# A change to a kernel

A Trainium2 kernel in raw Bass. Each change is traced through the code before it is run; then its result is given, and at the end why.

## The inputs

From the reference program:

~~~python
kernel_name = 'mk_conv_seq_d1_conv_nhwc256_f00ea6'
~~~

The reference program's inputs, by name, type and shape:

~~~text
x: float32 [16, 64, 64, 256]
L0_conv_qkv_w: float32 [256, 768]
L0_conv_qkv_b: float32 [768]
L0_conv_proj_w: float32 [256, 256]
L0_conv_proj_b: float32 [256]
L0_conv_n1_w: float32 [256]
L0_conv_n1_b: float32 [256]
L0_conv_n2_w: float32 [256]
L0_conv_n2_b: float32 [256]
L0_conv_mlp_w1: float32 [256, 512]
L0_conv_mlp_b1: float32 [512]
L0_conv_mlp_w2: float32 [512, 256]
L0_conv_mlp_b2: float32 [256]
~~~

## The kernel

This version passes the check below. Parts that the changes do not touch are left out, as marked.

~~~python
from contextlib import ExitStack
import numpy as np
import concourse.bass as bass
from concourse import mybir
ALU = mybir.AluOpType
ACT = mybir.ActivationFunctionType
F32 = mybir.dt.float32
F16 = mybir.dt.float16
BF16 = mybir.dt.bfloat16
U32 = mybir.dt.uint32
AX = mybir.AxisListType
P = 128
IMAGES, SIDE, C = 16, 64, 256
HEADS = 8
HD = C // HEADS
HID = 2 * C
G = C // P
HPG = HEADS // G
PAIRS = HEADS // 2
TS = 8
WIN = TS + 2
NK = WIN * WIN
NQ = TS * TS
TILES = SIDE // TS
SLOTS = TILES // 2
BPI = SIDE // TS
BANDS = IMAGES * BPI
TOK = TS * SIDE
BLOCKS = TOK // P
PITCH = SIDE + 2
HALF = TOK // 2
VW = 2 * HD + 1
VROW = PAIRS * VW
MT = HID // P
WS = 16.0
INV = 1.0 / WS
PS = 4.0
MASK0 = 3 * HD
KPAD = P - NK
KROW = HEADS * TILES * NK + KPAD
MASKED_Q, MASKED_K = -32768.0, 32768.0
SIGN, MAGNITUDE = 0x80000000, 0x7FFFFFFF
PAD_ROWS = SIDE + 1
V_ROWS = PAD_ROWS + IMAGES * SIDE * SIDE + PAD_ROWS
XT = 5
N_LOADS = 12 + 2 * PAIRS
N_ZERO = 7
V_BV, V_ALL = 8, 22
Q_DMAS, K_DMAS, V_DMAS = 3 * HPG + 1, 3 * HPG, 2
B_S, B_ST, B_AV = 3, 5, 7
SETUP_QK, SETUP_V, SETUP_1, SETUP_P = 3, 4, 6, 7
TURN_BANK = [1, 0]
K_BANK = [1, 2]
PROJ_BANK = [0, 1]
V_BANK = [0, 1]
Q_BANK = [2, 0]
OUT_BANK = [0, 2]
IN_BANK = [2, 0, 1, 2]
def bfloat16_bits(a):
    return (np.ascontiguousarray(a, np.float32).view(np.uint32) >> 16).astype(np.uint16)
def constants():
    ident = np.eye(P, dtype=np.float32)
    marks = np.zeros((2 * WIN, WIN, WIN), np.float16)
    for r in range(WIN):
        marks[r, r, :] = MASKED_K
        marks[WIN + r, :, r] = MASKED_K
    query = np.zeros((BPI, 2 * WIN, HEADS, TILES, TS, TS), np.float16)
    for b in range(BPI):
        for q in range(TS):
            first = min(max(TS * b + q - 1, 0), SIDE - 3)
            for r in range(WIN):
                if not first <= TS * b - 1 + r < first + 3:
                    query[b, r, :, :, q, :] = MASKED_Q
    for c in range(TILES):
        for q in range(TS):
            first = min(max(TS * c + q - 1, 0), SIDE - 3)
            for r in range(WIN):
                if not first <= TS * c - 1 + r < first + 3:
                    query[:, WIN + r, :, c, :, q] = MASKED_Q
    return {
        "ident": ident,
        "minus_ident": bfloat16_bits(-np.eye(P)),
# ... lines 83 to 85 left out
def build(nc, x, qkv_w, qkv_b, proj_w, proj_b, n1_w, n1_b, n2_w, n2_b, mlp_w1, mlp_b1, mlp_w2, mlp_b2,
          ident_c, minus_ident_c, key_marks_c, query_mask_c, out):
    v_rows = nc.dram_tensor("v_rows", (V_ROWS, 2 * VROW), F16).ap()
    with ExitStack() as ctx:
        def sb(name, shape, dt):
            return ctx.enter_context(nc.sbuf_tensor(name, shape, dt))
        def sem(name):
            return ctx.enter_context(nc.semaphore(name))
        ps = ctx.enter_context(nc.psum_tensor("ps", [P, 8, 512], F32))
# ... lines 95 to 98 left out
        w1_hi, w1_lo = sb("w1_hi", [P, G, HID], F16), sb("w1_lo", [P, G, HID], F16)
        w2_hi, w2_lo = sb("w2_hi", [P, MT, C], F16), sb("w2_lo", [P, MT, C], F16)
        n1w, n1b = sb("n1w", [P, G], F32), sb("n1b", [P, G], F32)
        n2w, n2b = sb("n2w", [P, G], F32), sb("n2b", [P, G], F32)
        bv_in, bv = sb("bv_in", [P, 2], F32), sb("bv", [P, 2], F32)
        b1_in, b1 = sb("b1_in", [P, MT], F32), sb("b1", [P, MT], F32)
        bqk_in, bqk = sb("bqk_in", [P, 2 * G], F32), sb("bqk", [P, 2 * G], F32)
        bp_in, bp = sb("bp_in", [P, G], F32), sb("bp", [P, G], F32)
        b2 = sb("b2", [P, G], F32)
        xT = [sb(f"xT{i}", [P, G, TOK], F32) for i in range(XT)]
        a_hi, a_lo = sb("a_hi", [P, G, TOK], F16), sb("a_lo", [P, G, TOK], F16)
        k_nat = sb("k_nat", [P, 2, G, TS, PITCH], F16)
        k_win = [sb(f"k_win{i}", [P, 2, G, TILES, NK], F16) for i in range(2)]
        keys = sb("keys", [P, 2, KROW], F16)
        q_nat = [sb(f"q_nat{i}", [P, 2, G, TILES, NQ], F16) for i in range(2)]
        queries = [sb(f"queries{i}", [P, HPG, G, TILES, NQ], F16) for i in range(2)]
        v_nat = sb("v_nat", [P, 2, BLOCKS * PAIRS, VW], F16)
        v_win = [sb(f"v_win{i}", [NK, TILES, 2, PAIRS, VW], F16) for i in range(2)]
        prob = [sb(f"prob{i}", [P, 512], F32) for i in range(2)]
        p_hi = [sb(f"p_hi{i}", [P, 512], F16) for i in range(2)]
        p_lo = [sb(f"p_lo{i}", [P, 512], F16) for i in range(2)]
        maxima = [sb(f"maxima{i}", [P, 2, PAIRS], BF16) for i in range(2)]
        recip = [sb(f"recip{i}", [P, PAIRS, 1], F32) for i in range(2)]
        o_norm = sb("o_norm", [P, TILES, PAIRS, HD], F32)
        o_hi = [sb(f"o_hi{i}", [P, 2, TOK], F16) for i in range(2)]
        o_lo = [sb(f"o_lo{i}", [P, 2, TOK], F16) for i in range(2)]
        ln1_s, ln1_u = sb("ln1_s", [P, G * TOK], F32), sb("ln1_u", [P, G * TOK], F32)
        ln2_s, ln2_u = sb("ln2_s", [P, G * TOK], F32), sb("ln2_u", [P, G * TOK], F32)
        h = [sb(f"h{i}", [P, G, TOK], F32) for i in range(2)]
        b_hi, b_lo = sb("b_hi", [P, G, TOK], F16), sb("b_lo", [P, G, TOK], F16)
        g32 = sb("g32", [P, MT, TOK], F32)
        g_hi, g_lo = sb("g_hi", [P, MT, TOK], F16), sb("g_lo", [P, MT, TOK], F16)
        y = [sb(f"y{i}", [P, TOK], F32) for i in range(G)]
        stage = keys[:].rearrange("p i k -> p (i k)").bitcast(F32)
        W_AT = {"qkv": (0, G, 3 * C), "proj": (G * 3 * C, 2, C), "w1": (G * 3 * C + 2 * C, G, HID),
                "w2": (G * 3 * C + 2 * C + G * HID, MT, C)}
        W_END = G * 3 * C + 2 * C + G * HID + MT * C
        def staged(name):
            at, n, m = W_AT[name]
            return stage[:, at:at + n * m]
        def staged3(name):
            at, n, m = W_AT[name]
            return staged(name).rearrange("p (n m) -> p n m", m=m)
        wqkv, wproj, w1, w2 = (staged3(n) for n in ("qkv", "proj", "w1", "w2"))
        wscaled = stage[:, W_END:W_END + G * 3 * C]
        ident_in, w_in, pads_in, marks_in, v_out = sem("ident_in"), sem("w_in"), sem("pads_in"), sem("marks_in"), sem("v_out")
        x_in = [sem(f"x_in{i}") for i in range(XT)]
        q_in = [sem("q_in0"), sem("q_in1")]
        k_in = [sem("k_in0"), sem("k_in1")]
        v_in = [sem("v_in0"), sem("v_in1")]
        y_out = [sem("y_out0"), sem("y_out1")]
        zeroed, setup_v, setup_pe, keys_zeroed = sem("zeroed"), sem("setup_v"), sem("setup_pe"), sem("keys_zeroed")
        pe_q, pe_k, pe_v, pe_proj, pe_m1, pe_m2 = (
            sem("pe_" + s) for s in ("q", "k", "v", "proj", "m1", "m2"))
        pe_s, pe_st, pe_av, pe_ot = (sem("pe_" + s) for s in ("s", "st", "av", "ot"))
        h_ready, hb_ready, abs1, abs2, sum1, sum2 = (sem("dve_" + s) for s in ("h", "hb", "abs1", "abs2", "sum1", "sum2"))
        asinh1, asinh2, y_ready = (sem("dve_" + s) for s in ("asinh1", "asinh2", "y"))
        q_lo_ready, k_lo_ready, v_lo_ready, o_lo_ready = (sem("dve_" + s) for s in ("q_lo", "k_lo", "v_lo", "o_lo"))
        max_ready = sem("dve_max")
        recip_ready, norm_ready = sem("dve_recip"), sem("dve_norm")
        sq1, ln1a, root1, log1, sq2, ln2a, root2, log2 = (
            sem("act_" + s) for s in ("sq1", "ln1a", "root1", "log1", "sq2", "ln2a", "root2", "log2"))
        q_hi_ready, k_hi_ready, v_hi_ready, o_hi_ready, gelu_ready, prob_ready, p_hi_ready = (
            sem("act_" + s) for s in ("q_hi", "k_hi", "v_hi", "o_hi", "gelu", "prob", "p_hi"))
        a_hi_ready, a_lo_ready, b_hi_ready, b_lo_ready, g_hi_ready, g_lo_ready, p_lo_ready = (
            sem("pool_" + s) for s in ("a_hi", "a_lo", "b_hi", "b_lo", "g_hi", "g_lo", "p_lo"))
        win_main = sem("act_win_main")
        win_bottom, win_top = sem("pool_win_bottom"), sem("pool_win_top")
        block = ctx.enter_context(nc.Block())
        def flat2(t):
            return t[:].rearrange("p g n -> p (g n)")
        def rows_of(ap):
            return ap.rearrange("p (i j) -> p i j", j=SIDE)
        def turned(o, half):
            return o[:, :, half * HALF:(half + 1) * HALF].rearrange("p e (c q) -> p c e q", q=NQ)
        def turn_bank(half):
            return ps[:, TURN_BANK[half], :].rearrange("p (c e q) -> p c e q", e=2, q=NQ)
        def key_window(par, head, c):
            at = (head * TILES + c) * NK
            return keys[0:MASK0 + 2 * WIN, par, at:at + P]
        def query_tile(par, head, c):
            return queries[par][0:MASK0 + 2 * WIN, head % HPG, head // HPG, c, :]
        def has(band):
            return not isinstance(band, int) or 0 <= band < BANDS
        def signals(t, per, n):
            return max(t * per + n, 0) if isinstance(t, int) else t * per + n
        def landed(band, dmas):
            return (band // 2) * (16 * dmas) + 16 * dmas if has(band) else 0
        def loaded(t):
            return 16 * (t // XT) + 16
        def run(step, first):
            for t in range(first, BANDS + 2):
                step(t, t % XT)
        @block.sync
        def _(sp):
            loads = [
                (minus_ident[:], minus_ident_c.bitcast(BF16)),
                (wqkv, qkv_w.rearrange("(g p) n -> p g n", p=P)),
                (w1, mlp_w1.rearrange("(g p) n -> p g n", p=P)),
                (w2, mlp_w2.rearrange("(m p) n -> p m n", p=P)),
                (n1w[:], n1_w.rearrange("(g p) -> p g", p=P)), (n1b[:], n1_b.rearrange("(g p) -> p g", p=P)),
                (n2w[:], n2_w.rearrange("(g p) -> p g", p=P)), (n2b[:], n2_b.rearrange("(g p) -> p g", p=P)),
                (b1_in[:], mlp_b1.rearrange("(m p) -> p m", p=P)),
                (bqk_in[:], qkv_b[0:2 * C].rearrange("(n p) -> p n", p=P)),
                (bp_in[:], proj_b.rearrange("(g p) -> p g", p=P)),
                (b2[:], mlp_b2.rearrange("(g p) -> p g", p=P)),
            ]
            wp = proj_w.rearrange("(p e d) n -> p d e n", p=PAIRS, e=2)
            bvp = qkv_b[2 * C:3 * C].rearrange("(p e d) -> p d e", p=PAIRS, e=2)
            for p in range(PAIRS):
                loads.append((wproj[HD * p:HD * p + HD], wp[p]))
                loads.append((bv_in[HD * p:HD * p + HD], bvp[p]))
            assert len(loads) == N_LOADS
            def load_x(t):
                sp.dma_start(xT[t % XT][:], x[t]).then_inc(x_in[t % XT], 16)
# ... lines 214 to 220 left out
            def place_queries(t, par, b):
                sp.wait_ge(q_lo_ready, signals(t, G, G))
                sp.wait_ge(pe_st, signals(t - 2, TILES, TILES))
                for part, lo in enumerate((0, 0, 1)):
                    for n in range(HPG):
                        sp.dma_start(queries[par][HD * part:HD * part + HD, n].rearrange("d g c q -> d (g c q)"),
                                     q_nat[par][HD * n:HD * n + HD, lo].rearrange("d g c q -> d (g c q)")
                                     ).then_inc(q_in[par], 16)
                sp.dma_start(queries[par][MASK0:MASK0 + 2 * WIN].rearrange("k n g c q -> k (n g c q)"),
                             query_mask_c[b]).then_inc(q_in[par], 16)
            def place_keys(t, par):
                sp.wait_ge(win_main, signals(t, 1, 1))
                if has(t + 1):
                    sp.wait_ge(win_bottom, signals(t, 1, 1))
                for part, lo in enumerate((0, 1, 0)):
                    for n in range(HPG):
                        to = keys[HD * part:HD * part + HD, par, 0:HEADS * TILES * NK].rearrange("d (g n k) -> d g n k", g=G, n=HPG)
                        sp.dma_start(to[:, :, n], k_win[par][HD * n:HD * n + HD, lo].rearrange("d g c k -> d g (c k)")
                                     ).then_inc(k_in[par], 16)
            def store_v(t):
                sp.wait_ge(v_lo_ready, signals(t, 2, 2))
                rows = v_rows[bass.ds(t * TOK + PAD_ROWS, TOK)]
                for lo in range(2):
                    sp.dma_start(rows[:, lo * VROW:(lo + 1) * VROW].rearrange("(k p) w -> p k w", p=P),
                                 v_nat[:, lo].rearrange("p (k a) w -> p k (a w)", a=PAIRS)).then_inc(v_out, 16)
            def gather_v(t, par):
                sp.wait_ge(pe_av, signals(t - 2, TILES, TILES))
                sp.wait_ge(v_out, signals(t + 1, 16 * V_DMAS, 16 * V_DMAS if has(t + 1) else 0))
                rows = v_rows[bass.ds(t * TOK, 2 * PAD_ROWS + TOK)]
                for c in range(TILES):
                    window = bass.AP(rows.tensor, rows.offset + c * TS * 2 * VROW,
                                     [[SIDE * 2 * VROW, WIN], [2 * VROW, WIN], [1, 2 * VROW]])
                    sp.dma_start(v_win[par][:, c].rearrange("k l a w -> k (l a w)"), window).then_inc(v_in[par], 16)
            def store_y(t, n):
                sp.wait_ge(y_ready, signals(t, 2, n + 1))
                sp.dma_start(out[t][:, n], y[n][:]).then_inc(y_out[n], 16)
            sp.wait_ge(zeroed, N_ZERO)
# ... lines 258 to 266 left out
            def step(t, u):
                par = t % 2
                if has(t + 1):
                    place_queries(t + 1, 1 - par, (t + 1) % BPI)
                    place_keys(t + 1, 1 - par)
                if t >= 0 and has(t + 4):
                    if has(t - 1):
                        sp.wait_ge(h_ready, signals(t - 1, G, G))
                    load_x(t + 4)
                if has(t + 2):
                    store_v(t + 2)
                if has(t + 1):
                    gather_v(t + 1, 1 - par)
                if has(t - 2):
                    store_y(t - 2, 0)
                    store_y(t - 2, 1)
# ... lines 283 to 286 left out
        def _(pe):
            def mm(o, a, b, start=False, stop=False):
                return pe.matmul(o, a, b, start=start, stop=stop, skip_group_check=True)
            def three(o, a_parts, b_parts, start, stop):
                (ah, al), (bh, bl) = a_parts, b_parts
                mm(o, ah, bh, start=start)
                mm(o, ah, bl)
                return mm(o, al, bh, stop=stop)
            def k_product(t, g):
                if g == 0:
                    pe.wait_ge(a_lo_ready, signals(t, G, G))
                    if has(t - 3):
                        pe.wait_ge(o_lo_ready, signals(t - 3, 2, 1))
                    else:
                        pe.wait_ge(v_lo_ready, signals(t - 1, 2, 2))
                elif has(t - 5):
                    pe.wait_ge(y_ready, signals(t - 5, 2, 2))
                else:
                    pe.wait_ge(q_lo_ready, signals(t - 1, G, 1))
                k_matmuls(g)
            def k_matmuls(g):
                for kg in range(G):
                    s = three(ps[:, K_BANK[g], :], [w[:, kg, C + g * P:C + (g + 1) * P] for w in (wqkv_hi, wqkv_lo)],
                              [a[:, kg, :] for a in (a_hi, a_lo)], kg == 0, kg == G - 1)
                s.then_inc(pe_k, 1)
            def q_product(t, g):
                if g == 1:
                    pe.wait_ge(v_lo_ready, signals(t, 2, 1))
                elif has(t - 4):
                    pe.wait_ge(gelu_ready, signals(t - 4, MT, 4))
                else:
                    pe.wait_ge(k_lo_ready, signals(t, G, 2))
                q_matmuls(g)
            def q_matmuls(g):
                for kg in range(G):
                    tok = [a[:, kg, :].rearrange("p (i c j) -> p c i j", c=TILES, j=TS) for a in (a_hi, a_lo)]
                    s = three(ps[:, Q_BANK[g], :], [w[:, kg, g * P:(g + 1) * P] for w in (wqkv_hi, wqkv_lo)],
                              tok, kg == 0, kg == G - 1)
                s.then_inc(pe_q, 1)
            def v_product(t, n):
                if has(t - 4):
                    pe.wait_ge(gelu_ready, signals(t - 4, MT, 2 + n))
                elif has(t - 3):
                    pe.wait_ge(h_ready, signals(t - 3, G, 1 + n))
                elif n == 0:
                    pe.wait_ge(q_lo_ready, signals(t - 1, G, 2))
                else:
                    pe.wait_ge(k_lo_ready, signals(t, G, 1))
                v_matmuls(n)
            def v_matmuls(n):
                for k in range(2):
                    tok = slice((2 * n + k) * P, (2 * n + k + 1) * P)
                    o = ps[:, V_BANK[n], k * C:(k + 1) * C]
                    for kg in range(G):
                        s = three(o, [a[:, kg, tok] for a in (a_hi, a_lo)],
                                  [w[:, kg, 2 * C:3 * C] for w in (wqkv_hi, wqkv_lo)], k == 0 and kg == 0, kg == G - 1)
                s.then_inc(pe_v, 1)
            def turn(t, half):
                pe.wait_ge(norm_ready, signals(t, TILES, TILES // 2 * (half + 1)))
                if half == 0:
                    if has(t + 2):
                        pe.wait_ge(v_lo_ready, signals(t + 2, 2, 2))
                    else:
                        pe.wait_ge(gelu_ready, signals(t - 2, MT, 3))
                elif has(t - 2):
                    pe.wait_ge(y_ready, signals(t - 2, 2, 1))
                else:
                    pe.wait_ge(q_lo_ready, signals(t + 2, G, 2))
# ... lines 355 to 359 left out
            def projection(t, par, g):
                if g == 0:
                    pe.wait_ge(o_lo_ready, signals(t, 2, 2))
                elif has(t + 3):
                    pe.wait_ge(k_lo_ready, signals(t + 3, G, 1))
                for e in range(2):
                    tok = [o[par][:, e, :].rearrange("p (c i j) -> p i c j", c=TILES, j=TS) for o in (o_hi, o_lo)]
                    s = three(ps[:, PROJ_BANK[g], :], [w[:, e, g * P:(g + 1) * P] for w in (wproj_hi, wproj_lo)],
                              tok, e == 0, e == 1)
                s.then_inc(pe_proj, 1)
            def mlp_in(t, m):
                if m == 0:
                    if has(t + 4):
                        pe.wait_ge(k_lo_ready, signals(t + 4, G, 2))
                    else:
                        pe.wait_ge(y_ready, signals(t - 1, 2, 2))
                elif m == 3:
                    pe.wait_ge(gelu_ready, signals(t, MT, 1))
                elif has(t + 1):
                    pe.wait_ge(h_ready, signals(t + 1, G, m))
                elif m == 1:
                    pe.wait_ge(y_ready, signals(t - 1, 2, 1))
                else:
                    pe.wait_ge(gelu_ready, signals(t - 1, MT, 3))
                for g in range(G):
                    if m == 0:
# ... lines 386 to 389 left out
            def mlp_out(t, g):
                if g == 0 and has(t + 4):
                    pe.wait_ge(q_lo_ready, signals(t + 4, G, 2))
                for m in range(MT):
                    if g == 0:
                        pe.wait_ge(g_lo_ready, signals(t, MT, m + 1))
                    s = three(ps[:, OUT_BANK[g], :], [w[:, m, g * P:(g + 1) * P] for w in (w2_hi, w2_lo)],
                              [g_[:, m, :] for g_ in (g_hi, g_lo)], m == 0, m == MT - 1)
                s.then_inc(pe_m2, 1)
            def scores(t, par, k):
                pe.wait_ge(max_ready, signals(t, SLOTS, k))
                if k == 0:
                    pe.wait_ge(q_in[par], landed(t, Q_DMAS))
                    pe.wait_ge(k_in[par], landed(t, K_DMAS))
                for n in range(2):
                    c = 2 * k + n
                    for p in range(PAIRS):
                        for e in range(2):
                            s = mm(ps[NQ * e:NQ * e + NQ, B_S + n, p * NK:(p + 1) * NK], query_tile(par, 2 * p + e, c),
                                   key_window(par, 2 * p + e, c)[:, 0:NK], start=(p == 0), stop=True)
                s.then_inc(pe_s, 1)
            def scores_t(t, par, c):
                pe.wait_ge(p_hi_ready, signals(t, TILES, c - 1))
                for p in range(PAIRS):
                    for e in range(2):
                        at = (2 * p + e) * NQ
                        mm(ps[:, B_ST + c % 2, at:at + NQ], key_window(par, 2 * p + e, c),
                           query_tile(par, 2 * p + e, c), start=(p == 0 and e == 0))
            def subtract_max(t, c):
                k = c // 2
                if c % 2 == 0:
                    pe.wait_ge(max_ready, signals(t, SLOTS, k + 1))
                for p in range(PAIRS):
                    a = maxima[k % 2][:, c % 2, p:p + 1]
                    column = bass.AP(a.tensor, a.offset, [list(a.ap[0]), [0, P]])
                    s = mm(ps[:, B_ST + c % 2, p * P:(p + 1) * P], column, minus_ident[:], stop=True)
                s.then_inc(pe_st, 1)
            def weighted(t, par, c):
                if c == 0:
                    pe.wait_ge(v_in[par], landed(t, TILES))
                pe.wait_ge(norm_ready, signals(t, TILES, c))
                pe.wait_ge(p_lo_ready, signals(t, TILES, c + 1))
                b = c % 2
                for p in range(PAIRS):
                    o = ps[:, B_AV, p * VW:(p + 1) * VW]
                    ph, pl = (q[b][0:NK, p * P:(p + 1) * P] for q in (p_hi, p_lo))
                    s = three(o, (ph, pl), (v_win[par][:, c, 0, p, :], v_win[par][:, c, 1, p, :]), p == 0, True)
                s.then_inc(pe_av, 1)
            def setup():
# ... lines 439 to 443 left out
                for e in range(2):
                    for p in range(PAIRS):
                        for g in range(G):
                            a = 2 * C + (2 * p + e) * HD
                            mm(ps[HD * p:HD * p + HD, SETUP_V + e, 0:1], wqkv[:, g, a:a + HD], n1b[:, g:g + 1],
                               start=(g == 0), stop=(g == 1))
                for m in range(MT):
                    for g in range(G):
                        s = mm(ps[:, SETUP_1, m:m + 1], w1[:, g, m * P:(m + 1) * P], n2b[:, g:g + 1],
# ... lines 453 to 486 left out
            def step(t, u):
                par = t % 2
                att, pre, post, fin, fill = has(t), has(t + 2), has(t - 1), has(t - 2), has(t + 3)
                for k in range(SLOTS):
                    ahead = (t, par, k + 1) if k + 1 < SLOTS else (t + 1, 1 - par, 0)
                    more = has(ahead[0])
                    if att:
                        subtract_max(t, 2 * k)
                        subtract_max(t, 2 * k + 1)
                    if more:
                        scores(*ahead)
                    if k == 0 and post:
                        turn(t - 1, 1)
                    if k == 0 and pre:
                        k_product(t + 2, 0)
                        k_product(t + 2, 1)
                    if k == 1 and fin:
                        mlp_in(t - 2, 0)
                        mlp_in(t - 2, 1)
                    if k == 2 and pre:
                        v_product(t + 2, 0)
                        v_product(t + 2, 1)
                    if k == 3 and fin:
                        mlp_out(t - 2, 0)
                    if att:
                        weighted(t, par, 2 * k)
                    if k == 0 and post:
                        projection(t - 1, 1 - par, 0)
                        projection(t - 1, 1 - par, 1)
                    if k == 1 and fin:
                        mlp_in(t - 2, 2)
                        mlp_in(t - 2, 3)
                    if k == 2 and pre:
                        q_product(t + 2, 0)
                        q_product(t + 2, 1)
                    if k == 2 and att:
                        turn(t, 0)
                    if k == 3 and fin:
                        mlp_out(t - 2, 1)
                    if att:
                        weighted(t, par, 2 * k + 1)
                    if more:
                        scores_t(ahead[0], ahead[1], 2 * ahead[2])
                        scores_t(ahead[0], ahead[1], 2 * ahead[2] + 1)
            pe.wait_ge(ident_in, 16)
            for t in range(-3, 0):
                opening(t)
            run(step, 0)
        @block.vector
        def _(v):
            def zero(ap, value=0.0):
                v.memset(ap, value).then_inc(zeroed, 1)
            count = [0]
            def link(ins):
                count[0] += 1
                ins.then_inc(setup_v, 1)
                v.wait_ge(setup_v, count[0])
            def split(hi, lo, src, parts, n):
                for cols, rowf, f in parts:
                    d = wscaled[:, cols]
                    if rowf is None:
                        link(v.tensor_scalar(d, src[:, cols], f, None, ALU.mult))
                    else:
                        link(v.tensor_scalar(d, src[:, cols], rowf, f, ALU.mult, ALU.mult))
                link(v.tensor_copy(hi, wscaled[:, 0:n]))
                link(v.tensor_tensor(lo, wscaled[:, 0:n], hi, ALU.subtract))
            def setup():
                v.wait_ge(w_in, 16 * N_LOADS)
                parts = []
                for g in range(G):
                    a = g * 3 * C
                    parts.append((slice(a, a + C), n1w[:, g:g + 1], WS * HD ** -0.5))
                    parts.append((slice(a + C, a + 3 * C), n1w[:, g:g + 1], WS))
                split(flat2(wqkv_hi), flat2(wqkv_lo), staged("qkv"), parts, G * 3 * C)
                v.wait_ge(setup_pe, 1)
                link(v.tensor_tensor(b1[:], b1_in[:], ps[:, SETUP_1, 0:MT], ALU.add))
                link(v.tensor_tensor(bv[:], bv_in[:], ps[:, SETUP_V:SETUP_V + 2, 0], ALU.add))
                assert count[0] == V_BV, count[0]
                split(flat2(wproj_hi), flat2(wproj_lo), staged("proj"), [(slice(0, 2 * C), None, PS)], 2 * C)
                split(flat2(w1_hi), flat2(w1_lo), staged("w1"),
                      [(slice(g * HID, (g + 1) * HID), n2w[:, g:g + 1], WS) for g in range(G)], G * HID)
                split(flat2(w2_hi), flat2(w2_lo), staged("w2"), [(slice(0, MT * C), None, WS)], MT * C)
                link(v.tensor_tensor(bqk[:], bqk_in[:], ps[:, SETUP_QK, 0:2 * G], ALU.add))
                link(v.tensor_scalar(bqk[:, 0:G], bqk[:, 0:G], WS * HD ** -0.5, None, ALU.mult))
                link(v.tensor_scalar(bqk[:, G:2 * G], bqk[:, G:2 * G], WS, None, ALU.mult))
                v.wait_ge(setup_pe, 2)
                link(v.tensor_tensor(bp[:], bp_in[:], ps[:, SETUP_P, 0:G], ALU.add))
                assert count[0] == V_ALL, count[0]
                v.memset(keys[:, :, HEADS * TILES * NK:KROW], 0.0).then_inc(keys_zeroed, 1)
            def magnitude(out, of, s):
                v.tensor_single_scalar(out.bitcast(U32), of.bitcast(U32), MAGNITUDE, ALU.bitwise_and).then_inc(s, 1)
            def magnitude_plus_root(u, root, s):
                v.tensor_tensor(u, u, root, ALU.add).then_inc(s, 1)
            def with_sign(out, sign_of, log, s):
                v.scalar_tensor_tensor(out=out.bitcast(U32), in0=sign_of.bitcast(U32), scalar=SIGN, in1=log.bitcast(U32),
                                       op0=ALU.bitwise_and, op1=ALU.bitwise_or).then_inc(s, 1)
            def magnitude1(t, u):
                v.wait_ge(x_in[u], loaded(t))
                v.wait_ge(a_lo_ready, signals(t - 1, G, G))
                magnitude(ln1_u[:], flat2(xT[u]), abs1)
            def sum1_(t):
                v.wait_ge(abs1, signals(t, 1, 1))
                v.wait_ge(root1, signals(t, 1, 1))
                magnitude_plus_root(ln1_u[:], ln1_s[:], sum1)
            def sign1(t, u):
                v.wait_ge(log1, signals(t, 1, 1))
                with_sign(ln1_u[:], flat2(xT[u]), ln1_s[:], asinh1)
            def magnitude2(t, par):
                v.wait_ge(h_ready, signals(t, G, G))
                v.wait_ge(b_lo_ready, signals(t - 1, G, G))
                magnitude(ln2_u[:], flat2(h[par]), abs2)
            def sum2_(t):
                v.wait_ge(abs2, signals(t, 1, 1))
                v.wait_ge(root2, signals(t, 1, 1))
                magnitude_plus_root(ln2_u[:], ln2_s[:], sum2)
            def sign2(t, par):
                v.wait_ge(log2, signals(t, 1, 1))
                with_sign(ln2_u[:], flat2(h[par]), ln2_s[:], asinh2)
            def h_from_projection(t, par, u, g):
                v.wait_ge(pe_proj, signals(t, G, g + 1))
                if g == 0 and has(t - 2):
                    v.wait_ge(y_ready, signals(t - 2, 2, 2))
                v.scalar_tensor_tensor(out=h[par][:, g, :], in0=ps[:, PROJ_BANK[g], :], scalar=bp[:, g:g + 1],
                                       in1=xT[u][:, g, :], op0=ALU.add, op1=ALU.add).then_inc(h_ready, 1)
            def q_low(t, par, g):
                v.wait_ge(q_hi_ready, signals(t, G, g + 1))
                v.scalar_tensor_tensor(
                    out=q_nat[par][:, 1, g].rearrange("p c q -> p (c q)"), in0=ps[:, Q_BANK[g], :], scalar=bqk[:, g:g + 1],
                    in1=q_nat[par][:, 0, g].rearrange("p c q -> p (c q)"),
                    op0=ALU.add, op1=ALU.subtract).then_inc(q_lo_ready, 1)
            def k_low(t, g):
                v.wait_ge(k_hi_ready, signals(t, G, g + 1))
                v.scalar_tensor_tensor(
                    out=k_nat[:, 1, g, :, 1:1 + SIDE], in0=rows_of(ps[:, K_BANK[g], :]), scalar=bqk[:, G + g:G + g + 1],
                    in1=k_nat[:, 0, g, :, 1:1 + SIDE], op0=ALU.add, op1=ALU.subtract).then_inc(k_lo_ready, 1)
            def v_low(t, n):
                v.wait_ge(v_hi_ready, signals(t, 2, n + 1))
                part = slice(2 * PAIRS * n, 2 * PAIRS * (n + 1))
                v.scalar_tensor_tensor(
                    out=v_nat[:, 1, part, 0:2 * HD], in0=ps[:, V_BANK[n], :].rearrange("p (a d) -> p a d", d=2 * HD),
                    scalar=INV, in1=v_nat[:, 0, part, 0:2 * HD], op0=ALU.mult, op1=ALU.subtract).then_inc(v_lo_ready, 1)
            def o_low(t, par, half):
                v.wait_ge(o_hi_ready, signals(t, 2, half + 1))
                v.tensor_tensor(turned(o_lo[par], half), turn_bank(half), turned(o_hi[par], half),
                                ALU.subtract).then_inc(o_lo_ready, 1)
            def h_plus_bias(t, par):
                v.wait_ge(asinh2, signals(t, 1, 1))
                for g in range(G):
                    v.tensor_scalar(h[par][:, g, :], h[par][:, g, :], b2[:, g:g + 1], None, ALU.add).then_inc(hb_ready, 1)
            def result(t, par, g):
                v.wait_ge(pe_m2, signals(t, 2, g + 1))
                v.wait_ge(y_out[g], signals(t, 16, 0))
                v.wait_ge(hb_ready, signals(t, G, g + 1))
                v.scalar_tensor_tensor(out=y[g][:], in0=ps[:, OUT_BANK[g], :], scalar=INV, in1=h[par][:, g, :],
                                       op0=ALU.mult, op1=ALU.add).then_inc(y_ready, 1)
            def maximum(t, k):
                v.wait_ge(pe_s, signals(t, SLOTS, k + 1))
                v.tensor_reduce(maxima[k % 2][:].rearrange("p n a -> p (n a)"),
                                ps[:, B_S:B_S + 2, 0:PAIRS * NK].rearrange("p n (a k) -> p n a k", k=NK),
                                AX.X, ALU.max).then_inc(max_ready, 1)
            def sum_reciprocal(t, c):
                v.wait_ge(pe_av, signals(t, TILES, c + 1))
                av = ps[:, B_AV, 0:VROW].rearrange("p (a w) -> p a w", w=VW)
                v.reciprocal(recip[c % 2][:], av[:, :, 2 * HD:VW]).then_inc(recip_ready, 1)
            def normalise(t, c):
                av = ps[:, B_AV, 0:VROW].rearrange("p (a w) -> p a w", w=VW)
                v.wait_ge(recip_ready, signals(t, TILES, c + 1))
                v.wait_ge(pe_ot, signals(t - 1, 2, c // (TILES // 2) + 1))
                for e in range(2):
                    r = slice(NQ * e, NQ * e + NQ)
                    s = v.tensor_tensor(o_norm[r, c], av[r, :, HD * e:HD * e + HD],
                                        recip[c % 2][r].to_broadcast([NQ, PAIRS, HD]), ALU.mult)
                s.then_inc(norm_ready, 1)
            def opening(t):
                if t == -3:
                    magnitude1(0, 0)
                    for t_ in k_win:
                        zero(t_[:].rearrange("p l g c k -> p (l g c k)").bitcast(U32), 0)
                    sum1_(0)
                    zero(k_nat[:].rearrange("p l g r j -> p (l g r j)"))
                    sign1(0, 0)
                    zero(v_nat[:, 1].rearrange("p a w -> p (a w)"))
                    zero(v_nat[:, 0].rearrange("p a w -> p (a w)"), PS)
                else:
                    if t == -2:
                        setup()
                    magnitude1(t + 3, t + 3)
                    k_low(t + 2, 0)
                    k_low(t + 2, 1)
                    sum1_(t + 3)
                    v_low(t + 2, 0)
                    v_low(t + 2, 1)
                    sign1(t + 3, t + 3)
                    q_low(t + 2, t % 2, 0)
                    q_low(t + 2, t % 2, 1)
                if t == -1:
                    maximum(0, 0)
            def step(t, u):
                par, old = t % 2, 1 - t % 2
                att, pre, post, fin, fill = has(t), has(t + 2), has(t - 1), has(t - 2), has(t + 3)
                for k in range(SLOTS):
                    ta, ka = (t, k + 1) if k + 1 < SLOTS else (t + 1, 0)
                    more = has(ta)
                    if k == 0 and fin:
                        sign2(t - 2, par)
                    if more:
                        maximum(ta, ka)
                    if k == 0 and post:
                        o_low(t - 1, old, 1)
                    if k == 0 and pre:
                        k_low(t + 2, 0)
                        k_low(t + 2, 1)
                    if k == 1 and fill:
                        sum1_(t + 3)
                    if k == 1 and post:
                        magnitude2(t - 1, old)
                    if k == 2 and fill:
                        sign1(t + 3, (u + 3) % XT)
                    if k == 2 and pre:
                        v_low(t + 2, 0)
                        v_low(t + 2, 1)
                    if k == 3 and att:
                        o_low(t, par, 0)
                    if k == 3 and post:
                        sum2_(t - 1)
                    if att:
                        sum_reciprocal(t, 2 * k)
                        normalise(t, 2 * k)
                    if k == 0 and fill:
                        magnitude1(t + 3, (u + 3) % XT)
                    if k == 0 and post:
                        h_from_projection(t - 1, old, (u - 1) % XT, 0)
                        h_from_projection(t - 1, old, (u - 1) % XT, 1)
                    if k == 1 and fin:
                        h_plus_bias(t - 2, par)
                    if k == 2 and pre:
                        q_low(t + 2, par, 0)
                        q_low(t + 2, par, 1)
                    if k == 3 and fin:
                        result(t - 2, par, 0)
                        result(t - 2, par, 1)
                    if att:
                        sum_reciprocal(t, 2 * k + 1)
                        normalise(t, 2 * k + 1)
            for t_ in queries:
                zero(t_[:].rearrange("p n g c q -> p (n g c q)").bitcast(U32), 0)
            for t in range(-3, 0):
                opening(t)
            run(step, 0)
        @block.scalar
        def _(act):
            log_exp_set, gelu_set = "natural_log_exp_and_others", "gelu_and_others"
            act.preload_act_table_set(log_exp_set)
            def square(s, of, sq):
                act.activation(s, of, ACT.Square).then_inc(sq, 1)
            def log_of_square(s, sq, ln, t):
                act.wait_ge(sq, signals(t, 1, 1))
                act.activation(s, s, ACT.Ln, bias=1.0).then_inc(ln, 1)
            def root(s, ln, rt, t):
                act.wait_ge(ln, signals(t, 1, 1))
                act.activation(s, s, ACT.Exp, scale=0.5).then_inc(rt, 1)
            def square1(t, u):
                act.wait_ge(x_in[u], loaded(t))
                act.wait_ge(asinh1, signals(t - 1, 1, 1))
                square(ln1_s[:], flat2(xT[u]), sq1)
            def log1_(t):
                act.wait_ge(sum1, signals(t, 1, 1))
                act.activation(ln1_s[:], ln1_u[:], ACT.Ln).then_inc(log1, 1)
            def square2(t, par):
                act.wait_ge(h_ready, signals(t, G, G))
                act.wait_ge(asinh2, signals(t - 1, 1, 1))
                square(ln2_s[:], flat2(h[par]), sq2)
            def log2_(t):
                act.wait_ge(sum2, signals(t, 1, 1))
                act.activation(ln2_s[:], ln2_u[:], ACT.Ln).then_inc(log2, 1)
            def q_high(t, par, g):
                act.wait_ge(pe_q, signals(t, G, g + 1))
                if g == 0:
                    act.wait_ge(q_in[par], landed(t - 2, Q_DMAS))
                act.activation(q_nat[par][:, 0, g].rearrange("p c q -> p (c q)"), ps[:, Q_BANK[g], :],
                               ACT.Identity, bias=bqk[:, g:g + 1]).then_inc(q_hi_ready, 1)
            def k_high(t, g):
                act.wait_ge(pe_k, signals(t, G, g + 1))
                if g == 0:
                    act.wait_ge(win_main, signals(t - 1, 1, 1))
                    act.wait_ge(win_top, signals(t - 1, 1, 1))
                act.activation(k_nat[:, 0, g, :, 1:1 + SIDE], rows_of(ps[:, K_BANK[g], :]),
                               ACT.Identity, bias=bqk[:, G + g:G + g + 1]).then_inc(k_hi_ready, 1)
# ... lines 775 to 787 left out
            def v_high(t, n):
                act.wait_ge(pe_v, signals(t, 2, n + 1))
                if n == 0:
                    act.wait_ge(v_out, signals(t, 16 * V_DMAS, 0))
                part = slice(2 * PAIRS * n, 2 * PAIRS * (n + 1))
                act.activation(v_nat[:, 0, part, 0:2 * HD], ps[:, V_BANK[n], :].rearrange("p (a d) -> p a d", d=2 * HD),
                               ACT.Copy, scale=INV).then_inc(v_hi_ready, 1)
            def o_high(t, par, half):
                act.wait_ge(pe_ot, signals(t, 2, half + 1))
                if half == 0:
                    act.wait_ge(pe_proj, signals(t - 2, G, G))
                act.activation(turned(o_hi[par], half), turn_bank(half), ACT.Copy).then_inc(o_hi_ready, 1)
            def probabilities(t, c):
                b = c % 2
                act.wait_ge(pe_st, signals(t, TILES, c + 1))
                act.wait_ge(p_lo_ready, signals(t, TILES, c - 1))
                act.activation(prob[b][0:NK], ps[0:NK, B_ST + b, :], ACT.Exp, scale=INV * INV).then_inc(prob_ready, 1)
                act.activation(p_hi[b][0:NK], ps[0:NK, B_ST + b, :], ACT.Exp, scale=INV * INV).then_inc(p_hi_ready, 1)
            def gelus(t):
                act.preload_act_table_set(gelu_set)
                act.wait_ge(g_lo_ready, signals(t - 1, MT, MT))
                for m in range(MT):
                    act.wait_ge(pe_m1, signals(t, MT, m + 1))
                    act.activation(g32[:, m, :], ps[:, IN_BANK[m], :], ACT.Gelu, bias=b1[:, m:m + 1],
                                   scale=INV).then_inc(gelu_ready, 1)
                act.preload_act_table_set(log_exp_set)
            def opening(t):
# ... lines 815 to 832 left out
            def step(t, u):
                par, old = t % 2, 1 - t % 2
                att, pre, post, fin, fill = has(t), has(t + 2), has(t - 1), has(t - 2), has(t + 3)
                for k in range(SLOTS):
                    if att:
                        probabilities(t, 2 * k)
                    if k == 0 and post:
                        o_high(t - 1, old, 1)
                    if k == 2 and fill:
                        log1_(t + 3)
                    if k == 3 and att:
                        o_high(t, par, 0)
                    if att:
                        probabilities(t, 2 * k + 1)
                    if k == 0 and pre:
                        k_high(t + 2, 0)
                        k_high(t + 2, 1)
                    if k == 0 and fill:
                        square1(t + 3, (u + 3) % XT)
                        log_of_square(ln1_s[:], sq1, ln1a, t + 3)
                        root(ln1_s[:], ln1a, root1, t + 3)
                    if k == 1 and fin:
                        gelus(t - 2)
                    if k == 2 and pre:
                        v_high(t + 2, 0)
                        v_high(t + 2, 1)
                    if k == 2 and post:
                        square2(t - 1, old)
                    if k == 2 and pre:
                        q_high(t + 2, par, 0)
                        q_high(t + 2, par, 1)
                    if k == 2 and post:
                        log_of_square(ln2_s[:], sq2, ln2a, t - 1)
                    if k == 3 and post:
                        root(ln2_s[:], ln2a, root2, t - 1)
                    if k == 3 and pre:
                        windows_main(t + 2, par, 0)
                        windows_main(t + 2, par, 1)
                    if k == 3 and post:
                        log2_(t - 1)
            for t in range(-3, 0):
                opening(t)
            run(step, 0)
        @block.gpsimd
        def _(pool):
            def p_low(t, c):
                pool.wait_ge(p_hi_ready, signals(t, TILES, c + 1))
                pool.wait_ge(pe_av, signals(t, TILES, c - 1))
                b = c % 2
                pool.tensor_tensor(p_lo[b][0:NK], prob[b][0:NK], p_hi[b][0:NK], ALU.subtract).then_inc(p_lo_ready, 1)
            def a_parts(t):
                pool.wait_ge(asinh1, signals(t, 1, 1))
                pool.wait_ge(pe_q, signals(t - 1, G, G))
                for g in range(G):
                    pool.tensor_copy(a_hi[:, g, :], ln1_u[:, g * TOK:(g + 1) * TOK]).then_inc(a_hi_ready, 1)
                    pool.wait_ge(a_hi_ready, signals(t, G, g + 1))
                    pool.tensor_tensor(a_lo[:, g, :], ln1_u[:, g * TOK:(g + 1) * TOK], a_hi[:, g, :],
                                       ALU.subtract).then_inc(a_lo_ready, 1)
            def b_parts(t):
                pool.wait_ge(asinh2, signals(t, 1, 1))
                pool.wait_ge(pe_m1, signals(t - 1, MT, MT))
                for g in range(G):
                    pool.tensor_copy(b_hi[:, g, :], ln2_u[:, g * TOK:(g + 1) * TOK]).then_inc(b_hi_ready, 1)
                    pool.wait_ge(b_hi_ready, signals(t, G, g + 1))
                    pool.tensor_tensor(b_lo[:, g, :], ln2_u[:, g * TOK:(g + 1) * TOK], b_hi[:, g, :],
                                       ALU.subtract).then_inc(b_lo_ready, 1)
            def g_parts(t, ms):
                pool.wait_ge(gelu_ready, signals(t, MT, ms[-1] + 1))
                pool.wait_ge(pe_m2, signals(t - 1, 2, 2))
                for m in ms:
                    pool.tensor_copy(g_hi[:, m, :], g32[:, m, :]).then_inc(g_hi_ready, 1)
                    pool.wait_ge(g_hi_ready, signals(t, MT, m + 1))
                    pool.tensor_tensor(g_lo[:, m, :], g32[:, m, :], g_hi[:, m, :], ALU.subtract).then_inc(g_lo_ready, 1)
            def windows_of(row, lo, g):
                a = k_nat[:, lo, g]
                return bass.AP(a.tensor, a.offset + row * PITCH, [list(a.ap[0]), [TS, TILES], [1, WIN]])
            def window_rows(par, lo, g):
                return k_win[par][:, lo, g].rearrange("p c (r j) -> p c r j", j=WIN)
            def windows_bottom(t, par):
                pool.wait_ge(k_lo_ready, signals(t + 1, G, G))
                for lo in range(2):
                    for g in range(G):
                        s = pool.tensor_copy(window_rows(par, lo, g)[:, :, WIN - 1], windows_of(0, lo, g))
                s.then_inc(win_bottom, 1)
            def windows_top(t, par):
                pool.wait_ge(k_in[par], landed(t - 2, K_DMAS))
                for lo in range(2):
                    for g in range(G):
                        s = pool.tensor_copy(window_rows(par, lo, g)[:, :, 0], windows_of(TS - 1, lo, g))
                s.then_inc(win_top, 1)
            def step(t, u):
                par, old = t % 2, 1 - t % 2
                att, pre, post, fin, fill = has(t), has(t + 2), has(t - 1), has(t - 2), has(t + 3)
                for k in range(SLOTS):
                    if att:
                        p_low(t, 2 * k)
                        p_low(t, 2 * k + 1)
                    if k == 0 and fin:
                        b_parts(t - 2)
                    if k == 0 and pre and has(t + 1):
                        windows_bottom(t + 1, old)
                    if k == 1 and fin:
                        g_parts(t - 2, (0, 1))
                    if k == 2 and fin:
                        g_parts(t - 2, (2, 3))
                    if k == 3 and fill:
                        a_parts(t + 3)
                    if k == 3 and pre and fill:
                        windows_top(t + 3, old)
            a_parts(0)
            pool.wait_ge(zeroed, N_ZERO)
            run(step, -2)
_INS = ["x", "qkv_w", "qkv_b", "proj_w", "proj_b", "n1_w", "n1_b", "n2_w", "n2_b", "mlp_w1", "mlp_b1", "mlp_w2", "mlp_b2"]
def kernel(**inputs):
    import concourse.bacc as _bacc
    from concourse.bass_utils import run_bass_kernel_spmd as _run
    nc = _bacc.Bacc("TRN2", target_bir_lowering=False, num_devices=1)
    arrays, args = {}, []
    x = np.asarray(inputs["x"]).reshape(BANDS, TOK, G, P).transpose(0, 3, 2, 1)
    given = [(n, np.ascontiguousarray(x if n == "x" else inputs["L0_conv_" + n])) for n in _INS]
    for name, a in given + list(constants().items()):
        arrays[f"in_{name}_dram"] = a
        args.append(nc.dram_tensor(f"in_{name}_dram", a.shape, mybir.dt.from_np(a.dtype), kind="ExternalInput").ap())
    args.append(nc.dram_tensor("out_dram", (BANDS, P, G, TOK), F32, kind="ExternalOutput").ap())
    build(nc, *args)
    r = _run(nc, [arrays], core_ids=[0])
    y = r.results[0]["out_dram"].transpose(0, 3, 2, 1)
    return np.ascontiguousarray(y).reshape(IMAGES, SIDE, SIDE, C)
~~~

## The check

Each version is built for the chip and then run in the instruction-level simulator with its race detector on. The run must end, and the outputs must be finite and agree with the reference within bounds. A version can fail by a data race, a semaphore race, a deadlock, NaN or inf, wrong values, a read of memory that it has not written, or a refusal by the build. The simulator fills memory that was never written with NaN and refuses most reads of bytes that still belong to an earlier tile.

## Change 1, to the kernel above

~~~diff
--- before.py
+++ after.py
@@ -35,6 +35,7 @@
 WS = 16.0
 INV = 1.0 / WS
 PS = 4.0
+GS = 4.0
 MASK0 = 3 * HD
 KPAD = P - NK
 KROW = HEADS * TILES * NK + KPAD
@@ -151,7 +152,7 @@
         pe_q, pe_k, pe_v, pe_proj, pe_m1, pe_m2 = (
             sem("pe_" + s) for s in ("q", "k", "v", "proj", "m1", "m2"))
         pe_s, pe_st, pe_av, pe_ot = (sem("pe_" + s) for s in ("s", "st", "av", "ot"))
-        h_ready, hb_ready, abs1, abs2, sum1, sum2 = (sem("dve_" + s) for s in ("h", "hb", "abs1", "abs2", "sum1", "sum2"))
+        h_ready, abs1, abs2, sum1, sum2 = (sem("dve_" + s) for s in ("h", "abs1", "abs2", "sum1", "sum2"))
         asinh1, asinh2, y_ready = (sem("dve_" + s) for s in ("asinh1", "asinh2", "y"))
         q_lo_ready, k_lo_ready, v_lo_ready, o_lo_ready = (sem("dve_" + s) for s in ("q_lo", "k_lo", "v_lo", "o_lo"))
         max_ready = sem("dve_max")
@@ -565,7 +566,7 @@
                 split(flat2(wproj_hi), flat2(wproj_lo), staged("proj"), [(slice(0, 2 * C), None, PS)], 2 * C)
                 split(flat2(w1_hi), flat2(w1_lo), staged("w1"),
                       [(slice(g * HID, (g + 1) * HID), n2w[:, g:g + 1], WS) for g in range(G)], G * HID)
-                split(flat2(w2_hi), flat2(w2_lo), staged("w2"), [(slice(0, MT * C), None, WS)], MT * C)
+                split(flat2(w2_hi), flat2(w2_lo), staged("w2"), [(slice(0, MT * C), None, GS)], MT * C)
                 link(v.tensor_tensor(bqk[:], bqk_in[:], ps[:, SETUP_QK, 0:2 * G], ALU.add))
                 link(v.tensor_scalar(bqk[:, 0:G], bqk[:, 0:G], WS * HD ** -0.5, None, ALU.mult))
                 link(v.tensor_scalar(bqk[:, G:2 * G], bqk[:, G:2 * G], WS, None, ALU.mult))
@@ -629,16 +630,11 @@
                 v.wait_ge(o_hi_ready, signals(t, 2, half + 1))
                 v.tensor_tensor(turned(o_lo[par], half), turn_bank(half), turned(o_hi[par], half),
                                 ALU.subtract).then_inc(o_lo_ready, 1)
-            def h_plus_bias(t, par):
-                v.wait_ge(asinh2, signals(t, 1, 1))
-                for g in range(G):
-                    v.tensor_scalar(h[par][:, g, :], h[par][:, g, :], b2[:, g:g + 1], None, ALU.add).then_inc(hb_ready, 1)
             def result(t, par, g):
                 v.wait_ge(pe_m2, signals(t, 2, g + 1))
                 v.wait_ge(y_out[g], signals(t, 16, 0))
-                v.wait_ge(hb_ready, signals(t, G, g + 1))
-                v.scalar_tensor_tensor(out=y[g][:], in0=ps[:, OUT_BANK[g], :], scalar=INV, in1=h[par][:, g, :],
-                                       op0=ALU.mult, op1=ALU.add).then_inc(y_ready, 1)
+                v.scalar_tensor_tensor(out=y[g][:], in0=ps[:, OUT_BANK[g], :], scalar=b2[:, g:g + 1], in1=h[par][:, g, :],
+                                       op0=ALU.add, op1=ALU.add).then_inc(y_ready, 1)
             def maximum(t, k):
                 v.wait_ge(pe_s, signals(t, SLOTS, k + 1))
                 v.tensor_reduce(maxima[k % 2][:].rearrange("p n a -> p (n a)"),
@@ -717,8 +713,6 @@
                     if k == 0 and post:
                         h_from_projection(t - 1, old, (u - 1) % XT, 0)
                         h_from_projection(t - 1, old, (u - 1) % XT, 1)
-                    if k == 1 and fin:
-                        h_plus_bias(t - 2, par)
                     if k == 2 and pre:
                         q_low(t + 2, par, 0)
                         q_low(t + 2, par, 1)
@@ -900,9 +894,10 @@
                 pool.wait_ge(gelu_ready, signals(t, MT, ms[-1] + 1))
                 pool.wait_ge(pe_m2, signals(t - 1, 2, 2))
                 for m in ms:
-                    pool.tensor_copy(g_hi[:, m, :], g32[:, m, :]).then_inc(g_hi_ready, 1)
+                    pool.tensor_scalar(g_hi[:, m, :], g32[:, m, :], 1.0 / GS, None, ALU.mult).then_inc(g_hi_ready, 1)
                     pool.wait_ge(g_hi_ready, signals(t, MT, m + 1))
-                    pool.tensor_tensor(g_lo[:, m, :], g32[:, m, :], g_hi[:, m, :], ALU.subtract).then_inc(g_lo_ready, 1)
+                    pool.scalar_tensor_tensor(out=g_lo[:, m, :], in0=g32[:, m, :], scalar=1.0 / GS, in1=g_hi[:, m, :],
+                                              op0=ALU.mult, op1=ALU.subtract).then_inc(g_lo_ready, 1)
             def windows_of(row, lo, g):
                 a = k_nat[:, lo, g]
                 return bass.AP(a.tensor, a.offset + row * PITCH, [list(a.ap[0]), [TS, TILES], [1, WIN]])
~~~

### Trace

1. Hunks in order.
 - Constants: `GS = 4.0` is added.
 - Semaphores: the name `hb_ready` goes from a tuple, with its string `"hb"`.
 - Setup `split` for `w2_hi`, `w2_lo`: the factor changes from WS = 16 to GS = 4.
 - Vector: `h_plus_bias` is removed, which wrote `h[par]`, waited on `asinh2` and raised `hb_ready`.
 - Vector `result`: the `hb_ready` wait goes, the scalar becomes `b2[:, g:g + 1]`, op0 becomes add. It touches OUT_BANK [0, 2], `y`, `h`.
 - Vector `step`: the call at k == 1 goes.
 - Pool `g_parts`: `tensor_copy` becomes `tensor_scalar` by 0.25, and `tensor_tensor` becomes `scalar_tensor_tensor`. They touch `g32`, `g_hi`, `g_lo`.

2. Names. The tuple now has five targets, and its generator has the five strings "h", "abs1", "abs2", "sum1", "sum2", so unpacking matches. Printed uses of `hb_ready` were only in `h_plus_bias` and `result`; both are gone. `GS` stands at module level, before `build` and its closures run.

3. Algebra of the scaling. `w2_hi + w2_lo` now approximates 4·w2. `g_hi` is f16(g/4), and `g_lo` is g/4 − `g_hi`, because op0 multiplies `g32` by 0.25 and op1 subtracts in1. `three` sums hi·hi + hi·lo + lo·hi, so the bank holds (g/4)·(4·w2) = g·w2 with no leftover factor. `result` then computes (bank + b2) + h. Before, it was bank/16 + (h + b2). The two agree up to rounding. If INV had stayed, the value would be off by 16, but it is dropped in the same line.

4. Do other readers share those buffers under the old scale? `w2_hi`/`w2_lo` are read in printed code, beyond the `split` that forms them, only by `mlp_out`; `g_hi`/`g_lo`, beyond `g_parts`, likewise. `gelus` keeps `scale=INV` for w1, which still carries WS, so g32 is unscaled gelu. Does anyone else want h with b2 included? `square2`, `magnitude2` and `sign2` all read h before the old bias was added, so they see the same h. `store_y` reads `y` only.

5. Range and precision. Powers of two scale exactly in fp32. Dividing g by 4 moves fp16 away from overflow. The residues get smaller: a g/4 near 0.25 has a residue of at most about 2^-13, whose fp16 spacing near subnormals is 2^-24, an error around 3e-8. A weight factor of 4 instead of 16 costs two bits of subnormal room in `w2_lo`, again an absolute error near 3e-8 in 4·w2. Products are summed in fp32. This is far below a plausible bound, though the bound itself is not printed.

6. Setup count. `split` for w2 still issues one `tensor_scalar`, one `tensor_copy` and one `tensor_tensor`, three links in all, so V_ALL = 22 is unchanged. `rowf is None` gives `v.tensor_scalar(d, src, 4.0, None, mult)`.

7. Waits lost with `h_plus_bias`: `asinh2 >= t+1` on Vector, and `hb_ready` in `result`. First question: is the read of `h[par]` in `result(t)` ordered after its write by `h_from_projection(t)`? The Trainium skill says the pipeline drain does not make a same-engine read-after-write safe. Both are Vector, so a wait is needed. `magnitude2(t, par)` runs `v.wait_ge(h_ready, signals(t, G, G))`. First trip: band 0 has h written at step 1, k = 0; `magnitude2(0)` at step 1, k = 1 waits h_ready ≥ 2; `result(0)` comes at step 2, k = 3. Middle: band 40 waits ≥ 82 at step 41, with `result(40)` at step 42. Last: band 127 is written at step 128, waited for at step 128 (≥ 256), read at step 129. That same-queue wait precedes the read every time.

8. Could the next write of h overtake readers? `h_from_projection(t+2)` waits at g == 0 for `y_ready ≥ 2t+2`, so both `result(t)` reads are complete. Take band 0: band 2 is written at step 3 after y_ready ≥ 2. ScalarE's `square2(0)` reads h at step 1; sq2 → ln2a → root2, then Vector's sum2 → log2, and Vector waits `log2` in `sign2(0)` at step 2, before step 3. So that cross-engine read is ordered as well.

9. Does losing the `asinh2` wait expose `sign2` itself? `sign2(t-2)` reads `h` and writes `ln2_u` at step t, k = 0. The next `ln2_u` writer is `magnitude2(t-1)` at step t, k = 1, which waits `b_lo_ready ≥ 2(t-1)`; Pool's `b_parts(t-2)` begins with `pool.wait_ge(asinh2, signals(t, 1, 1))` for that band. For step 2: b_lo_ready ≥ 2, issued only after asinh2 ≥ 1. At step 129 no `magnitude2` follows, and nothing writes `ln2_u` or h again.
 ScalarE's `square2` waits for the previous asinh2 on its own queue before touching `ln2_s`. Closed.

10. Is b2 written before `result` reads it? `(b2[:], mlp_b2...)` is in the loads, and Vector's `setup` at t = -2 opens with `v.wait_ge(w_in, 16 * N_LOADS)`. The wait site within the omitted sync lines raising `w_in` is not printed; the old code read the same b2 later on the same queue after the same wait. Step 2 is later than -2.

11. Operand legality in `result`: in0 in PSUM, in1 in SBUF, a [P,1] fp32 scalar in SBUF, output `y` in SBUF. One PSUM tensor input is within the limit the Trainium skill gives for Vector. The form matches `h_from_projection`, with `bp` as scalar.

12. Pool operands: `g32` fp32 and `g_hi`, `g_lo` fp16, all in SBUF, so there is no PSUM access. Is `scalar_tensor_tensor` on Pool accepted? The printed code uses it only on Vector, and the Trainium skill does not say for Pool. No printed rule refuses it; this stays open as the main uncertainty.

13. Pool ordering. The second instruction reads `g_hi[:, m]` after `pool.wait_ge(g_hi_ready, signals(t, MT, m + 1))`; for t = 0, m = 0 the value is 1, for t = 127, m = 3 it is 512. Overwriting `g_hi` waits `pe_m2 ≥ 2t`. ScalarE rewrites `g32` after `g_lo_ready ≥ 4t`, raised by the new last reader. All increments remain in place, four per band each.

14. Bank traffic and cycles. `result` still waits `pe_m2`, so bank 0 or 2 is read after the matmuls; `y_ready` keeps two per band. Removing waits adds no edge, so no new cycle appears; the `y_out` wait ensures y is free.

15. Weighing. No fault follows from the printed lines. The riskiest new access is `result` reading h without `hb_ready`, which `v.wait_ge(h_ready, signals(t, G, G))` in `magnitude2` closes. Residual doubt lies with the Pool instruction form and the unprinted bound. The forecast is a pass.

Verdict before the run: it passes the check (chance of passing: 88 in 100).

### Result

The version was refused by the build.

~~~text
ValueError: I-85700: Engine Pool is invalid for TensorScalarPtr instruction. Must be DVE. A scalar_tensor_tensor runs only on the Vector engine (DVE), and the compiler refuses the program. Use nc.vector.scalar_tensor_tensor
  line 939, in _: run(step, -2)
  line 192, in run: step(t, t % XT)
  line 930, in step: g_parts(t - 2, (0, 1))
  line 899, in g_parts: pool.scalar_tensor_tensor(out=g_lo[:, m, :], in0=g32[:, m, :], scalar=1.0 / GS, in1=g_hi[:, m, :],
~~~

## Trying a fix

The message refuses `pool.scalar_tensor_tensor` at line 899, reached through `g_parts(t - 2, (0, 1))` at line 930: a TensorScalarPtr instruction is legal only on the Vector engine. Change 1 put that form on Pool for `g_lo`, the form that step 12 left open; it is the only such Pool call printed. The preceding `pool.tensor_scalar` was built without complaint. A repair can supply g/4 as an operand, so that Pool can subtract `g_hi` with `tensor_tensor`. Scaling `g32[:, m, :]` in place does this without a new buffer, because `g_parts` is its only printed reader and the next `gelus` waits for `g_lo_ready`. The copy then needs a wait for the scaling. `g_hi_ready` is waited on only in `g_parts`, so it can carry eight increments per band: 2m + 1 for the scaling, 2m + 2 for the copy.

~~~diff
--- before.py
+++ after.py
@@ -895,8 +895,9 @@
                 pool.wait_ge(pe_m2, signals(t - 1, 2, 2))
                 for m in ms:
-                    pool.tensor_scalar(g_hi[:, m, :], g32[:, m, :], 1.0 / GS, None, ALU.mult).then_inc(g_hi_ready, 1)
-                    pool.wait_ge(g_hi_ready, signals(t, MT, m + 1))
-                    pool.scalar_tensor_tensor(out=g_lo[:, m, :], in0=g32[:, m, :], scalar=1.0 / GS, in1=g_hi[:, m, :],
-                                              op0=ALU.mult, op1=ALU.subtract).then_inc(g_lo_ready, 1)
+                    pool.tensor_scalar(g32[:, m, :], g32[:, m, :], 1.0 / GS, None, ALU.mult).then_inc(g_hi_ready, 1)
+                    pool.wait_ge(g_hi_ready, signals(t, 2 * MT, 2 * m + 1))
+                    pool.tensor_copy(g_hi[:, m, :], g32[:, m, :]).then_inc(g_hi_ready, 1)
+                    pool.wait_ge(g_hi_ready, signals(t, 2 * MT, 2 * m + 2))
+                    pool.tensor_tensor(g_lo[:, m, :], g32[:, m, :], g_hi[:, m, :], ALU.subtract).then_inc(g_lo_ready, 1)
             def windows_of(row, lo, g):
                 a = k_nat[:, lo, g]
~~~

Only `tensor_scalar`, `tensor_copy` and `tensor_tensor` remain in `g_parts`, so the refused form is gone. The new in-place write of `g32` follows `gelu_ready` and precedes `g_lo_ready`, on which ScalarE waits before rewriting it. The doubled counts run from 1 to 1024 at band 127, and each increment after a wait is ordered behind it. The scaling by 0.25 is exact. The small remaining risk is a later build check or a value bound that the first refusal hid. Chance of passing: 91 in 100.

The patched version passed the check.

The run confirms that the `scalar_tensor_tensor` on Pool was the only thing the check refused, and that the in-place scaling with doubled `g_hi_ready` counts passes; the patched version was not run on a chip. That `g_hi_ready` is waited on only in `g_parts` was read from the printed lines; the left-out lines could not be checked by reading. The patch cures the fault and keeps the whole scaling. It gives up the unscaled `g32` and adds one Pool instruction and one wait per m. The residue could instead be formed on Vector, where the form is legal.

## Why change 1 failed

The deciding rule comes from the build's message: `scalar_tensor_tensor` exists only on the Vector engine, whatever its operands. Before the change the kernel kept to it, because `g_parts` formed its residue with `pool.tensor_tensor`, which needs no scalar operand. Putting the scale into the subtract removed that protection.

On a chip. The build refuses this version, so no program exists and nothing reaches a chip.

The trace in hindsight. Step 12 asked the right question, "Is `scalar_tensor_tensor` on Pool accepted?", but "No printed rule refuses it" is no evidence that the form exists there, and step 15 still forecast a pass. The printed code gave a hint, not proof: before the change every printed `scalar_tensor_tensor` was a `v.` call, while Pool's printed compute calls were only `tensor_copy` and `tensor_tensor`. A new instruction form on an engine deserved more doubt than a chance of 88 leaves.

The algebra of step 3 and the ordering argued in steps 7 to 9 were not reached by the refused build. The patched version keeps the scaling and goes without the removed `asinh2` and `hb_ready` waits of Vector, and it passed, which agrees with those steps.

To carry over. When a change gives an engine an instruction form that the passing kernel issues only on another engine, check that the form exists there: `scalar_tensor_tensor` is Vector-only, and this change used it on Pool to put a scale into the subtract.
